# A change to a kernel

A Trainium2 kernel in Tile for eight cores. Each change is traced through the code before it is run; then its result is given, and at the end why.

## The inputs

From the reference program:

~~~python
kernel_name = 'mk_seq_postln_d1_jaxref_r4_0ec9a3'
~~~

The reference program's inputs, by name, type and shape, before any split over the cores:

~~~text
L0_attn_hidden_states: bfloat16 [4, 1024, 512]
L0_attn_Wq: bfloat16 [512, 512]
L0_attn_Wk: bfloat16 [512, 512]
L0_attn_Wv: bfloat16 [512, 512]
L0_attn_Wo: bfloat16 [512, 512]
L0_attn_learnable_bias: bfloat16 [32, 256]
L0_attn_softmax_offset: bfloat16 [32]
L0_ffn_weight: bfloat16 [512, 512]
L0_ffn_bias: bfloat16 [512]
~~~

## The kernel

This version passes the check below. Lines that stand in the diff are not repeated here, as marked.

~~~python
import numpy as np
import ml_dtypes
import concourse.bass as bass
import concourse.tile as tile
from concourse import mybir
F32 = mybir.dt.float32
BF = mybir.dt.bfloat16
U32 = mybir.dt.uint32
ACT = mybir.ActivationFunctionType
ALU = mybir.AluOpType
AX = mybir.AxisListType
# ... lines 12 to 23 stand in the diff
    half = HD // 2
    inv = 1.0 / 10000.0 ** (np.arange(half, dtype=np.float32) / half)
    fr = np.outer(np.arange(S, dtype=np.float32), inv.astype(np.float32))
    c, s = np.cos(fr), np.sin(fr)
    p = np.arange(128) % HD
    cos = c[:, p % half].T
    sin = (np.where(p < half, -1.0, 1.0)[None, :] * s[:, p % half]).T
    cs = np.stack([cos, sin], axis=1)
# ... lines 32 to 41 stand in the diff
    wq, wk, wv, wo = (ins["L0_attn_W" + c] for c in "qkvo")
# ... lines 43 to 67 stand in the diff
        lbt = ctile([H, 256], BF, "lbt")
# ... lines 69 to 118 stand in the diff
        nc.sync.dma_start(out=wfr[:], in_=wf[:, :])
        fbias = ctile([128, 512], BF, "fbias")
# ... lines 121 to 139 stand in the diff
                out=am[:], in_=src.rearrange("p (g k) -> p g k", k=32), axis=AX.X,
                op=ALU.max, apply_absolute_value=True,
            )
            nc.vector.tensor_scalar_max(am[:], am[:], 1.1754943508222875e-38)
            sc = pool.tile([P, 16], F32, name="q_sc")
            nc.vector.tensor_scalar(
                out=sc[:].bitcast(U32), in0=am[:].bitcast(U32), scalar1=0x7F800000,
                scalar2=None, op0=ALU.bitwise_and,
            )
            s4 = pool.tile([P, 16], F32, name="q_s4")
            hi = pool.tile([P, 16], F32, name="q_hi")
            lo = pool.tile([P, 16], F32, name="q_lo")
            nc.vector.tensor_scalar_mul(s4[:], sc[:], 0.25)
            nc.vector.tensor_scalar_mul(hi[:], sc[:], 1.5)
            nc.vector.tensor_scalar_mul(lo[:], sc[:], -1.5)
            e = pool.tile([P, 512], F32, name="q_e")
            nc.vector.tensor_scalar(
                out=e[:].bitcast(U32), in0=src.bitcast(U32), scalar1=0x7F800000,
                scalar2=None, op0=ALU.bitwise_and,
            )
            g = lambda ap: ap.rearrange("p (g k) -> p g k", k=32)
            b = lambda ap: ap.unsqueeze(2).to_broadcast([P, 16, 32])
            nc.vector.tensor_tensor(out=g(e[:]), in0=g(e[:]), in1=b(s4[:]), op=ALU.max)
            r = pool.tile([P, 512], F32, name="q_r")
            C = 1.5 * 2.0**22
            nc.vector.scalar_tensor_tensor(out=r[:], in0=e[:], scalar=C, in1=src, op0=ALU.mult, op1=ALU.add)
            nc.vector.scalar_tensor_tensor(out=r[:], in0=e[:], scalar=-C, in1=r[:], op0=ALU.mult, op1=ALU.add)
            nc.vector.tensor_tensor(out=g(r[:]), in0=g(r[:]), in1=b(hi[:]), op=ALU.min)
            nc.vector.tensor_tensor(out=g(outt), in0=g(r[:]), in1=b(lo[:]), op=ALU.max)
        wfT = ctile([128, 8, 4, 64], BF, "wfT")
        def ffn_weight():
            wff = wk2.tile([64, 512], F32, name="x1")
            nc.gpsimd.tensor_copy(wff[:], wfr[:])
            wfq = wk2.tile([64, 512], BF, name="aq")
            quant(wff[:], wfq[:], wk2, 64)
            yield
            wfT_m = ctile([128, 4, 64], BF, "wfT_m")
            pt = ps_m.tile([128, 4, 64], BF, name="misc")
            for k in range(4):
                nc.tensor.transpose(pt[:, k, :], wfq[:, 128 * k : 128 * k + 128], ident[0:64, 0:64])
            nc.vector.tensor_copy(wfT_m[:], pt[:])
            with tc.collective(replica_groups=GROUPS, shared_outs=[wfT[:]], sems=1) as cc:
                (recv,) = cc.sems
                inc = cc.remote_dma_broadcast_einops(
                    wfT[:].rearrange("p s k n -> p s (k n)"),
# ... lines 185 to 381 stand in the diff
            mv = wk2.tile([128, 2], F32, name="bmv")
            nc.vector.bn_aggr(mv[:], st[:])
            ve = wk2.tile([128, 1], F32, name="ve")
            nc.gpsimd.tensor_scalar_add(ve[:], mv[:, 1:2], 1e-5)
            rs = wk2.tile([128, 1], F32, name="rs")
            nc.gpsimd.tensor_tensor(out=rs[:], in0=ve[:], in1=mhalf[:], op=ALU.pow)
# ... lines 388 to 394 stand in the diff
            y = wk2.tile([128, 512], F32, name="y")
            nc.vector.tensor_tensor(out=y[:], in0=ps[:], in1=xq[:, t, :], op=ALU.add)
            x1 = wk2.tile([128, 512], F32, name="x1")
            layernorm(y, x1[:])
            yield
            z = wk2.tile([128, 512], F32, name="z")
            nc.gpsimd.tensor_tensor(out=z[:], in0=x1[:], in1=fbias[:], op=ALU.add)
            a = wk2.tile([128, 512], BF, name="aq")
            quant(x1[:], a[:], wk2, 128)
            yield
            pt = ps_m.tile([128, 4, 128], BF, name="misc")
            for k in range(4):
                nc.tensor.transpose(pt[:, k, :], a[:, 128 * k : 128 * k + 128], ident)
            aT = wk2.tile([128, 4, 128], BF, name="aT")
            nc.vector.tensor_copy(aT[:], pt[:])
            ps = ps_m.tile([128, 512], F32, name="misc")
            for k in range(4):
                nc.tensor.matmul(ps[:], lhsT=aT[:, k, :], rhs=wfT[:, :, k, :], start=(k == 0), stop=(k == 3))
            y2 = wk2.tile([128, 512], F32, name="y2")
            nc.vector.tensor_tensor(out=y2[:], in0=ps[:], in1=z[:], op=ALU.add)
            yield
            mine = wk2.tile([128, 512], BF, name="mine")
            layernorm(y2, mine[:])
            every = wk2.tile([128, 8, 512], BF, name="every")
            with tc.collective(replica_groups=GROUPS, shared_outs=[every[:]], sems=1) as cc:
# ... lines 420 to 450 stand in the diff
~~~

## The check

Each version is built for the chip and then run in the instruction-level simulator with its race detector on. The run must end, and the outputs must be finite and agree with the reference within bounds. A version can fail by a data race, a semaphore race, a deadlock, NaN or inf, wrong values, a read of memory that it has not written, or a refusal by the build. The simulator fills memory that was never written with NaN and refuses most reads of bytes that still belong to an earlier tile. Tile gives a tile its slot at its first write; tiles of one tag take their slots in the order in which the code first writes them, while other ready work may be reordered; a deadlock over slots is found when the kernel is built.

## Change 1, to the kernel above

~~~diff
--- before.py
+++ after.py
@@ -12,12 +12,18 @@
 GROUPS = [list(range(8))]
 S = 1024
 D = 512
-H = 32
+H = 16
 HD = 16
 NT = 4
+S_BUFS, O_BUFS, M_BUFS = 3, 1, 1
 def input_shard_spec():
     return {
         "L0_attn_hidden_states": (("core_a", "core_b"), None, None),
+        "L0_attn_Wq": ("hbm", None),
+        "L0_attn_Wk": ("hbm", None),
+        "L0_attn_Wv": ("hbm", None),
+        "L0_attn_learnable_bias": ("hbm", None),
+        "L0_attn_softmax_offset": ("hbm",),
         "L0_ffn_weight": (("core_a", "core_b", "hbm"), None),
     }
 def _tables():
@@ -32,10 +38,12 @@
     ident = np.eye(128)
     swap = np.zeros((128, 128))
     swap[np.arange(128), np.arange(128) ^ 8] = 1.0
-    mats = np.stack([ident, swap], axis=1)
-    bf = ml_dtypes.bfloat16
-    csr = cs.reshape(128, 2, 8, 128)[:, :, :, ::-1].reshape(128, 2, S)
-    return np.ascontiguousarray(csr).astype(bf), np.ascontiguousarray(mats).astype(bf)
+    mats = np.stack([ident, swap, ident[::-1]], axis=1)
+    mask = np.zeros((128, 8, 128))
+    for h in range(8):
+        mask[16 * h : 16 * h + 16, h, :] = 1.0
+    f = lambda a: np.ascontiguousarray(a).astype(ml_dtypes.bfloat16)
+    return f(cs), f(mats), f(mask)
 def kernel(tc: tile.TileContext, ins: dict, outs: list) -> None:
     nc = tc.nc
     x = ins["L0_attn_hidden_states"]
@@ -43,25 +51,23 @@
     lb, off = ins["L0_attn_learnable_bias"], ins["L0_attn_softmax_offset"]
     wf, fb = ins["L0_ffn_weight"], ins["L0_ffn_bias"]
     out = outs[0]
-    csr_np, mats_np = _tables()
-    csr_d = nc.inline_tensor(csr_np, name="roper")
-    qm_np = np.zeros((128, 2), np.float32)
-    pp = np.arange(128) % 32
-    qm_np[:, 0] = np.where(pp < 16, 0.25, 0.0)
-    qm_np[:, 1] = np.where(pp >= 16, 0.25, 0.0)
-    qm_d = nc.inline_tensor(qm_np, name="qm_tab")
+    cs_np, mats_np, mask_np = _tables()
+    cs_d = nc.inline_tensor(cs_np, name="rope_tab")
     mats_d = nc.inline_tensor(mats_np, name="mats_tab")
+    mask_d = nc.inline_tensor(mask_np, name="mask_tab")
     pid = nc.partition_id()
     par = pid % 2
+    bat = pid // 2
     from contextlib import ExitStack
     with ExitStack() as ctx:
         cst = ctx.enter_context(tc.sbuf_pool(name="cst", bufs=1))
         wk2 = ctx.enter_context(tc.sbuf_pool(name="wk2", bufs=2))
-        wk3 = ctx.enter_context(tc.sbuf_pool(name="wk3", bufs=3))
-        ps_s = ctx.enter_context(tc.psum_pool(name="ps_s", bufs=2))
-        ps_o = ctx.enter_context(tc.psum_pool(name="ps_o", bufs=2))
-        ps_m = ctx.enter_context(tc.psum_pool(name="ps_m", bufs=2))
-        dram = nc.dram_tensor("epad_d", [H, 704], BF)
+        ppool = ctx.enter_context(tc.sbuf_pool(name="ppool", bufs=8))
+        ps_s = ctx.enter_context(tc.psum_pool(name="ps_s", bufs=S_BUFS))
+        ps_o = ctx.enter_context(tc.psum_pool(name="ps_o", bufs=O_BUFS))
+        ps_m = ctx.enter_context(tc.psum_pool(name="ps_m", bufs=M_BUFS))
+        ROWL = 512
+        epad = nc.dram_tensor("epad_d", [H, ROWL], BF)
         def ctile(shape, dt, name):
             return cst.tile(shape, dt, name=name)
         xr = x[0]
@@ -69,50 +75,45 @@
         nc.scalar.dma_start(out=lbt[:], in_=lb[:, :])
         offb = ctile([128, H], BF, "offb")
         nc.scalar.dma_start(out=offb[:], in_=off[:].unsqueeze(0).to_broadcast([128, H]))
-        qmask = ctile([128, 2], F32, "qmask")
-        nc.scalar.dma_start(out=qmask[:], in_=qm_d[:, :])
-        wkT = ctile([128, 4, 512], BF, "wkT")
-        wqT = ctile([128, 4, 512], BF, "wqT")
-        wvT = ctile([128, 4, 512], BF, "wvT")
+        wkT = ctile([128, 4, 256], BF, "wkT")
+        wqT = ctile([128, 4, 256], BF, "wqT")
+        wvT = ctile([128, 4, 256], BF, "wvT")
         woT = ctile([128, 4, 512], BF, "woT")
         xT = [ctile([128, 4, 256], BF, f"xT{t}") for t in range(NT)]
         cs = ctile([128, 2, S], BF, "cs")
-        mats = ctile([128, 2, 128], BF, "mats")
-        ident, swap = mats[:, 0, :], mats[:, 1, :]
+        mats = ctile([128, 3, 128], BF, "mats")
+        mask = ctile([128, 8, 128], BF, "mask")
+        ident, swap, flip = mats[:, 0, :], mats[:, 1, :], mats[:, 2, :]
         nc.sync.dma_start_transpose(out=xT[0][:], in_=xr[0:256, :])
         nc.sync.dma_start_transpose(out=wkT[:], in_=wk[:, :])
         nc.scalar.dma_start(out=mats[:], in_=mats_d[:, :, :])
-        nc.scalar.dma_start(out=cs[:], in_=csr_d[:, :, :])
+        nc.scalar.dma_start(out=cs[:, :, 0:256], in_=cs_d[:, :, 0:256])
         nc.sync.dma_start_transpose(out=wqT[:], in_=wq[:, :])
+        nc.scalar.dma_start(out=mask[:], in_=mask_d[:, :, :])
         nc.sync.dma_start_transpose(out=wvT[:], in_=wv[:, :])
         warm = ctile([128, 512], BF, "warm")
         nc.gpsimd.memset(warm[:], 0.0)
         wps = ps_s.tile([128, 2, 512], F32, name="S")
         for i in range(9):
             nc.tensor.matmul(wps[:, i % 2, :], lhsT=warm[:, 0:128], rhs=warm[:], start=True, stop=True)
-        ROWL = 640
         ev = ctile([H, ROWL], BF, "ev")
-        nc.vector.memset(ev[:, 0:191], 0.0)
-        nc.vector.memset(ev[:, 447:ROWL], 1.0)
-        nc.scalar.activation(ev[:, 191:447], lbt[:], ACT.Exp)
+        nc.vector.memset(ev[:, 0:128], 1.0)
+        nc.vector.memset(ev[:, 384:ROWL], 0.0)
+        nc.scalar.activation(ev[:, 128:384], lbt[:, ::-1], ACT.Exp)
         expoff = ctile([128, H], F32, "expoff")
         nc.scalar.activation(expoff[:], offb[:], ACT.Exp)
-        epad = dram
-        nc.sync.dma_start(out=epad[:, bass.ds((1 - par) * 64, ROWL)], in_=ev[:])
+        nc.scalar.dma_start(out=epad[:, :], in_=ev[:])
         eb = ctile([128, H, 384], BF, "eb")
         for h0 in range(0, H, 8):
             base = epad[:, :]
-            ebr = wk2.tile([128, 8, 320], BF, name="ebr")
-            nc.gpsimd.dma_start(
-                out=ebr[:],
-                in_=bass.AP(tensor=base.tensor, offset=base.offset + h0 * 704 + 128,
-                            ap=[[1, 128], [704, 8], [1, 320]]),
+            nc.scalar.dma_start(
+                out=eb[:, h0 : h0 + 8, :],
+                in_=bass.AP(tensor=base.tensor, offset=base.offset + h0 * ROWL,
+                            ap=[[1, 128], [ROWL, 8], [1, 384]]),
             )
-            ev6 = eb[:, h0 : h0 + 8, :].rearrange("p h (d u r) -> p h d u r", u=2, r=64)
-            for d in range(3):
-                for u in range(2):
-                    nc.gpsimd.tensor_copy(ev6[:, :, d, u, :], ebr[:, :, 128 * d : 128 * d + 64])
-        for t in range(1, NT):
+        nc.sync.dma_start_transpose(out=xT[1][:], in_=xr[256:512, :])
+        nc.sync.dma_start(out=cs[:, :, 256:S], in_=cs_d[:, :, 256:S])
+        for t in range(2, NT):
             nc.sync.dma_start_transpose(out=xT[t][:], in_=xr[256 * t : 256 * t + 256, :])
         nc.sync.dma_start_transpose(out=woT[:], in_=wo[:, :])
         wfr = ctile([64, 512], BF, "wfr")
@@ -121,19 +122,10 @@
         nc.sync.dma_start(out=fbias[:], in_=fb[:].unsqueeze(0).to_broadcast([128, 512]))
         xq = ctile([128, NT, 512], BF, "xq")
         for t in range(NT):
-            for a in range(2):
-                src = xr[128 * (2 * t + a) : 128 * (2 * t + a) + 128, :]
-                nc.sync.dma_start(
-                    out=xq[64 * a : 64 * a + 64, t, :], in_=src[bass.ds(par * 64, 64), :]
-                )
+            src = xr[256 * t : 256 * t + 256, :]
+            nc.sync.dma_start(out=xq[:, t, :], in_=src[bass.ds(par * 128, 128), :])
         mhalf = ctile([128, 1], F32, "mhalf")
         nc.vector.memset(mhalf[:], -0.5)
-        csq = ctile([128, 2, NT, 128], BF, "csq")
-        for i in range(2):
-            nc.vector.tensor_copy(
-                csq[:, i].rearrange("p t (a r) -> p (t a) r", r=64),
-                cs[:, i].rearrange("p (n q) -> p n q", q=128)[:, :, bass.ds((1 - par) * 64, 64)][:, :, ::-1],
-            )
         def quant(src, outt, pool, P):
             am = pool.tile([P, 16], F32, name="q_am")
             nc.vector.tensor_reduce(
@@ -185,197 +177,152 @@
                     wfT_m[:].rearrange("p k n -> p (k n)"), remote_sem=recv, repeat="R p f -> S p R f")
                 cc.wait_inc(recv, inc, acquire=[wfT[:]])
             yield
-        NP = 6
-        pt0 = [ctile([128, 4, 256], BF, f"pz{i}") for i in range(2)]
-        pbd = [ctile([128, 2, 512], BF, f"pb{i}") for i in range(NP)]
-        for tz in pt0 + pbd:
-            nc.gpsimd.memset(tz[:, :, 0:64], 0.0)
-        kT = [ctile([128, 4, 256], BF, f"kT{t}") for t in range(NT)]
-        qT = [[ctile([128, 4, 128], BF, f"qT{t}_{e}") for e in range(2)] for t in range(NT)]
-        V = [ctile([128, H, 17], BF, f"V{j}") for j in range(8)]
-        for j in range(8):
-            nc.gpsimd.memset(V[j][:, :, 16:17], 1.0)
-        def rope(t, ps, cosv, sinv, c, outs_):
-            kb = wk2.tile([128, 512], BF, name="kb")
-            nc.scalar.copy(kb[:], ps)
-            ps2 = ps_m.tile([128, 512], F32, name="misc")
-            nc.tensor.matmul(ps2[:], lhsT=swap, rhs=kb[:], start=True, stop=True)
-            m1 = wk2.tile([128, 512], BF, name="m1")
-            m2 = wk2.tile([128, 512], BF, name="m2")
-            v = lambda t_: t_[:].rearrange("p (c r) -> p c r", c=c)
-            eng = nc.vector if t < 2 else nc.gpsimd
-            eng.tensor_tensor(out=v(m1), in0=v(kb), in1=cosv, op=ALU.mult)
-            nc.vector.tensor_tensor(out=v(m2), in0=v(ps2), in1=sinv, op=ALU.mult)
-            eng.tensor_tensor(out=outs_, in0=v(m1), in1=v(m2), op=ALU.add)
+        kT = [ctile([128, 2, 256], BF, f"kT{t}") for t in range(NT)]
+        qm = [ctile([128, 2, 8, 128], BF, f"qm{n}") for n in range(8)]
+        for n in range(2, 8):
+            nc.gpsimd.memset(qm[n][:], 0.0)
+        V = [ctile([128, 2, H, 17], BF, f"V{t}") for t in range(NT)]
+        for t in range(NT):
+            nc.gpsimd.memset(V[t][:, :, :, 16:17], 1.0)
         def proj(t):
             if t == 0:
                 sa = ps_s.tile([128, 2, 512], F32, name="S")
-                sb = ps_s.tile([128, 2, 512], F32, name="S")
-                pss = iter([sa[:, 0, :], sa[:, 1, :], sb[:, 0, :], sb[:, 1, :]])
+                pss = iter([sa[:, 0, :], sa[:, 1, :]])
             def mps():
                 if t == 0:
                     r = next(pss, None)
                     if r is not None:
                         return r
                 return ps_m.tile([128, 512], F32, name="misc")[:]
-            xTr = wk2.tile([128, 4, 256], BF, name="xTr")
-            ceng = nc.vector if t == 0 else nc.gpsimd
-            for a in range(2):
-                ceng.tensor_copy(
-                    xTr[:, :, 128 * a : 128 * a + 128], xT[t][:, :, 128 * a : 128 * a + 128][:, :, ::-1])
-            xqT = wk2.tile([128, 4, 2, 64], BF, name="xqT")
-            nc.vector.tensor_copy(
-                xqT[:],
-                xT[t][:].rearrange("p k (n q) -> p k n q", q=128)[:, :, :, bass.ds(par * 64, 64)],
-            )
-            yield
-            def kproj(cp):
+            csv = [cs[:, i : i + 1, 256 * t : 256 * t + 256].to_broadcast([128, 2, 256]) for i in range(2)]
+            def project(wT):
                 ps = mps()
-                for c2 in range(2):
-                    c = 2 * cp + c2
+                for c in range(2):
                     for k in range(4):
                         nc.tensor.matmul(
-                            ps[:, 256 * c2 : 256 * c2 + 256],
-                            lhsT=wkT[:, k, 128 * c : 128 * c + 128],
-                            rhs=xTr[:, k, :], start=(k == 0), stop=(k == 3),
-                        )
-                tb = lambda i: cs[:, i : i + 1, 256 * t : 256 * t + 256].to_broadcast([128, 2, 256])
-                rope(t, ps, tb(0), tb(1), 2, kT[t][:, 2 * cp : 2 * cp + 2, :])
-            def qproj():
-                ps = mps()
-                for c in range(4):
-                    for k in range(4):
-                        nc.tensor.matmul(
-                            ps[:, 128 * c : 128 * c + 128],
-                            lhsT=wqT[:, k, 128 * c : 128 * c + 128],
-                            rhs=xqT[:, k, :, :].rearrange("p a r -> p (a r)"), start=(k == 0), stop=(k == 3),
-                        )
-                qr = wk2.tile([128, 4, 128], BF, name="qr")
-                tb = lambda i: csq[:, i, t : t + 1, :].to_broadcast([128, 4, 128])
-                rope(t, ps, tb(0), tb(1), 4, qr[:])
-                for e in range(2):
-                    nc.vector.tensor_scalar_mul(qT[t][e][:], qr[:], qmask[:, e : e + 1])
-            def vproj(j):
-                ps = mps()
+                            ps[:, 256 * c : 256 * c + 256], lhsT=wT[:, k, 128 * c : 128 * c + 128],
+                            rhs=xT[t][:, k, :], start=(k == 0), stop=(k == 3))
+                    if c == 0:
+                        yield None
+                kb = wk2.tile([128, 2, 256], BF, name="kb")
+                nc.scalar.copy(kb[:].rearrange("p c r -> p (c r)"), ps)
+                if t == 0:
+                    nc.tensor.matmul(ps, lhsT=swap, rhs=kb[:].rearrange("p c r -> p (c r)"), start=True, stop=True)
+                    sw = ps.rearrange("p (c r) -> p c r", c=2)
+                else:
+                    sw_t = wk2.tile([128, 2, 256], BF, name="ksw")
+                    for g in range(16):
+                        q = g ^ 1
+                        nc.sync.dma_start(out=sw_t[8 * g : 8 * g + 8], in_=kb[8 * q : 8 * q + 8])
+                    sw = sw_t[:]
+                yield kb, sw
+            def rope(kb, sw, dst):
+                m1 = wk2.tile([128, 2, 256], BF, name="m1")
+                m2 = wk2.tile([128, 2, 256], BF, name="m2")
+                eng = nc.vector if t == 0 else nc.gpsimd
+                eng.tensor_tensor(out=m1[:], in0=kb[:], in1=csv[0], op=ALU.mult)
+                nc.vector.tensor_tensor(out=m2[:], in0=sw, in1=csv[1], op=ALU.mult)
+                nc.vector.tensor_tensor(out=dst, in0=m1[:], in1=m2[:], op=ALU.add)
+            for kv in project(wqT):
+                if kv is None:
+                    yield
+            qk_, qs_ = kv
+            yield
+            for kv in project(wkT):
+                if kv is None:
+                    yield
+            kk_, ks_ = kv
+            yield
+            qr = wk2.tile([128, 2, 2, 128], BF, name="qr")
+            rope(qk_, qs_, qr[:].rearrange("p c a r -> p c (a r)"))
+            rope(kk_, ks_, kT[t][:])
+            for a in range(2):
+                n = 2 * t + a
+                nc.vector.tensor_tensor(
+                    out=qm[n][:], in0=qr[:, :, a, ::-1].unsqueeze(2).to_broadcast([128, 2, 8, 128]),
+                    in1=mask[:].unsqueeze(1).to_broadcast([128, 2, 8, 128]), op=ALU.mult)
+            yield
+            ps = mps()
+            for a in range(2):
                 for k in range(4):
                     nc.tensor.matmul(
-                        ps, lhsT=xTr[:, k, 128 * (j % 2) : 128 * (j % 2) + 128],
-                        rhs=wvT[:, k, :], start=(k == 0), stop=(k == 3),
-                    )
-                vsrc = ps.rearrange("p (h d) -> p h d", d=16)
-                if t < 2:
-                    nc.scalar.copy(V[j][:, :, 0:16], vsrc)
-                else:
-                    nc.vector.tensor_copy(V[j][:, :, 0:16], vsrc)
-            kproj(0)
-            yield
-            qproj()
-            yield
-            vproj(2 * t)
-            yield
-            vproj(2 * t + 1)
-            yield
-            kproj(1)
-            yield
-        def qk(dst, ch, rg, e, t, jb, n0, nn):
-            nc.tensor.matmul(
-                dst,
-                lhsT=kT[jb // 2][32 * rg : 32 * rg + 32, ch, 128 * (jb % 2) : 128 * (jb % 2) + 128],
-                rhs=qT[t][e][32 * rg : 32 * rg + 32, ch, 64 * n0 : 64 * n0 + 64 * nn],
-                start=True, stop=True,
-            )
-        cnt = [0, 0]
-        attnTs = [ctile([128, 4, 128], BF, f"attnT{t}") for t in range(NT)]
-        den_all = ctile([128, NT, H], F32, "den_all")
-        def attention(t):
-            attn = wk2.tile([128, 512], BF, name="attn")
-            attnT = attnTs[t]
-            for half in range(2):
-                O = ps_o.tile([128, 16, 17], F32, name="O")
-                for ch in (2 * half, 2 * half + 1):
-                    def pv(hl, slots):
-                        for i, (ap, jb) in enumerate(slots):
-                            nc.tensor.matmul(
-                                O[:, hl % 16, :], lhsT=ap, rhs=V[jb][:, hl, :],
-                                start=(i == 0), stop=(i == len(slots) - 1),
-                            )
-                    if t == 0:
-                        for g in range(2):
-                            st = ps_s.tile([128, 2, 512], F32, name="S")
-                            for e in range(2):
-                                for b in range(2):
-                                    qk(st[:, b, 192 * e : 192 * e + 64], ch, 2 * g + b, e, 0, 1, 1, 1)
-                                    qk(st[:, b, 192 * e + 64 : 192 * e + 192], ch, 2 * g + b, e, 0, 0, 0, 2)
-                            P = pt0[cnt[0] % 2]
-                            cnt[0] += 1
-                            nc.scalar.activation(
-                                P[:, :, 64:256].rearrange("p (b e) c -> p b e c", e=2),
-                                st[:, :, 0:384].rearrange("p b (e c) -> p b e c", e=2), ACT.Exp)
-                            h0 = 8 * ch + 4 * g
-                            nc.vector.tensor_tensor(
-                                out=P[:, :, 64:256], in0=P[:, :, 64:256],
-                                in1=eb[:, h0 : h0 + 4, 0:192], op=ALU.mult)
-                            for b in range(2):
-                                for e in range(2):
-                                    i = 2 * b + e
-                                    pv(h0 + i, [(P[:, i, 0:128], 1), (P[:, i, 128:256], 0)])
-                            yield
-                        continue
-                    rest = {}
-                    for g in range(2):
-                        if t == 2:
-                            st = ps_s.tile([128, 2, 512], F32, name="S")
-                            for e in range(2):
-                                for b in range(2):
-                                    for i, jb in enumerate((1, 0)):
-                                        qk(st[:, b, 256 * e + 128 * i : 256 * e + 128 * i + 128], ch, 2 * g + b, e, t, jb, 0, 2)
-                            R = wk3.tile([128, 2, 512], BF, name="R")
-                            nc.scalar.activation(R[:], st[:], ACT.Exp)
-                            for b in range(2):
-                                for e in range(2):
-                                    rest[2 * g + b, e] = [(R[:, b, 256 * e + 128 * i : 256 * e + 128 * i + 128], jb) for i, jb in enumerate((1, 0))]
-                        for e in range(2):
-                            if t == 3:
-                                st = ps_s.tile([128, 2, 512], F32, name="S")
-                                for b in range(2):
-                                    for i, jb in enumerate((3, 2, 1, 0)):
-                                        qk(st[:, b, 128 * i : 128 * i + 128], ch, 2 * g + b, e, t, jb, 0, 2)
-                                R = wk3.tile([128, 2, 512], BF, name="R")
-                                nc.scalar.activation(R[:], st[:], ACT.Exp)
-                                for b in range(2):
-                                    rest[2 * g + b, e] = [(R[:, b, 128 * i : 128 * i + 128], jb) for i, jb in enumerate((3, 2, 1, 0))]
-                            st = ps_s.tile([128, 2, 512], F32, name="S")
-                            for b in range(2):
-                                rg = 2 * g + b
-                                qk(st[:, b, 0:64], ch, rg, e, t, 2 * t + 1, 1, 1)
-                                for i, jb in enumerate((2 * t, 2 * t - 1, 2 * t - 2)):
-                                    qk(st[:, b, 64 + 128 * i : 192 + 128 * i], ch, rg, e, t, jb, 0, 2)
-                            P = pbd[cnt[1] % NP]
-                            cnt[1] += 1
-                            nc.scalar.activation(P[:, :, 64:512], st[:, :, 0:448], ACT.Exp)
-                            h0 = 8 * ch + 4 * g + e
-                            nc.vector.tensor_tensor(
-                                out=P[:, :, 64:448], in0=P[:, :, 64:448],
-                                in1=eb[:, h0 : h0 + 3 : 2, :], op=ALU.mult)
-                            for b in range(2):
-                                rg = 2 * g + b
-                                slots = rest.get((rg, e), []) + [
-                                    (P[:, b, 128 * i : 128 * i + 128], jb)
-                                    for i, jb in enumerate((2 * t + 1, 2 * t, 2 * t - 1, 2 * t - 2))
-                                ]
-                                pv(8 * ch + 2 * rg + e, slots)
-                            yield
-                dn = den_all[:, t, 16 * half : 16 * half + 16]
-                nc.vector.tensor_tensor(out=dn, in0=O[:, :, 16], in1=expoff[:, 16 * half : 16 * half + 16], op=ALU.add)
-                rc = wk2.tile([128, 16], F32, name="rc")
+                        ps[:, 256 * a : 256 * a + 256], lhsT=xT[t][:, k, 128 * a : 128 * a + 128],
+                        rhs=wvT[:, k, :], start=(k == 0), stop=(k == 3))
+            nc.vector.tensor_copy(
+                V[t][:, :, :, 0:16], ps.rearrange("p (a h d) -> p a h d", a=2, d=16))
+            yield
+        den_all = ctile([128, 8, H], F32, "den_all")
+        mine_a = [ctile([128, 2, 2, 128], BF, f"mine_a{t}") for t in range(NT)]
+        every_a = [ctile([128, 8, 512], BF, f"every_a{t}") for t in range(NT)]
+        LAG = 3
+        def tile_units(n):
+            units = [(jb, ch) for jb in range(n, -1, -1) for ch in range(2)]
+            if n == 7:
+                pass
+            return units
+        def attention():
+            pend = []
+            Os = {}
+            def finish(n):
+                O = Os.pop(n)
+                t, a = divmod(n, 2)
+                dn = den_all[:, n, :]
+                nc.vector.tensor_tensor(out=dn, in0=O[:, :, 16], in1=expoff[:], op=ALU.add)
+                rc = wk2.tile([128, H], F32, name="rc")
                 nc.vector.reciprocal(rc[:], dn)
+                attn = wk2.tile([128, 256], BF, name="attn")
                 nc.vector.tensor_tensor(
-                    out=attn[:, 256 * half : 256 * half + 256].rearrange("p (h d) -> p h d", d=16),
-                    in0=O[:, :, 0:16], in1=rc[:].unsqueeze(2).to_broadcast([128, 16, 16]), op=ALU.mult)
-                pt = ps_m.tile([128, 2, 128], BF, name="misc")
+                    out=attn[:].rearrange("p (h d) -> p h d", d=16),
+                    in0=O[:, :, 0:16], in1=rc[:].unsqueeze(2).to_broadcast([128, H, 16]), op=ALU.mult)
+                pt = ps_m.tile([128, 2, 128], F32, name="misc")
                 for k in range(2):
-                    nc.tensor.transpose(pt[:, k, :], attn[:, 256 * half + 128 * k : 256 * half + 128 * k + 128], ident)
-                nc.vector.tensor_copy(attnT[:, 2 * half : 2 * half + 2, :], pt[:])
+                    nc.tensor.matmul(pt[:, k, :], lhsT=attn[:, 128 * k : 128 * k + 128], rhs=flip,
+                                     start=True, stop=True)
+                nc.vector.tensor_copy(mine_a[t][:, a], pt[:])
+                if a == 1:
+                    exchange(t)
+            def pv():
+                n, jb, ch, P, first, last = pend.pop(0)
+                if first and ch == 0:
+                    Os[n] = ps_o.tile([128, H, 17], F32, name="O")
+                O = Os[n]
+                for h in range(8):
+                    nc.tensor.matmul(
+                        O[:, 8 * ch + h, :], lhsT=P[:, h, :], rhs=V[jb // 2][:, jb % 2, 8 * ch + h, :],
+                        start=first and ch == 0 and h == 0, stop=last and ch == 1 and h == 7)
+                if last and ch == 1:
+                    finish(n)
+            for n in range(8):
+                us = tile_units(n)
+                for i, (jb, ch) in enumerate(us):
+                    st = ps_s.tile([128, 2, 512], F32, name="S")
+                    for b in range(2):
+                        nc.tensor.matmul(
+                            st[:, b, :], lhsT=kT[jb // 2][:, ch, 128 * (jb % 2) : 128 * (jb % 2) + 128],
+                            rhs=qm[n][:, ch, 4 * b : 4 * b + 4, :].rearrange("p h r -> p (h r)"),
+                            start=True, stop=True)
+                    P = ppool.tile([128, 8, 128], BF, name="P")
+                    nc.scalar.activation(
+                        P[:].rearrange("p h r -> p (h r)"), st[:].rearrange("p b c -> p (b c)"), ACT.Exp, scale=0.25)
+                    dn = n - jb
+                    if dn < 3:
+                        nc.vector.tensor_tensor(
+                            out=P[:], in0=P[:], in1=eb[:, 8 * ch : 8 * ch + 8, 128 * (2 - dn) : 128 * (2 - dn) + 128],
+                            op=ALU.mult)
+                    pend.append((n, jb, ch, P, i < 2, i >= len(us) - 2))
+                    if len(pend) > LAG:
+                        pv()
+                    yield n
+            while pend:
+                pv()
+            yield 8
+        def exchange(t):
+            with tc.collective(replica_groups=GROUPS, shared_outs=[every_a[t][:]], sems=1) as cc:
+                (recv,) = cc.sems
+                inc = cc.remote_dma_broadcast_einops(
+                    every_a[t][:], mine_a[t][:].rearrange("p a c r -> p (a c r)"),
+                    remote_sem=recv, repeat="R p f -> S p R f")
+                cc.wait_inc(recv, inc, acquire=[every_a[t][:]])
         def layernorm(y, o):
             st = wk2.tile([128, 6], F32, name="bst")
             nc.vector.bn_stats(st[:], y[:])
@@ -388,7 +335,10 @@
             nc.vector.tensor_scalar(out=o, in0=y[:], scalar1=mv[:, 0:1], scalar2=rs[:],
                                     op0=ALU.subtract, op1=ALU.mult)
         def post(t):
-            attnT = attnTs[t]
+            attnT = wk2.tile([128, 4, 128], BF, name="attnT")
+            nc.vector.tensor_copy(
+                attnT[:].rearrange("p (s c) r -> p s (c r)", s=2),
+                every_a[t][:].rearrange("p s (a f) -> p (s a) f", a=2)[:, bass.ds(4 * bat + par, 2, 2), :])
             ps = ps_m.tile([128, 512], F32, name="misc")
             for k in range(4):
                 nc.tensor.matmul(ps[:], lhsT=attnT[:, k, :], rhs=woT[:, k, :], start=(k == 0), stop=(k == 3))
@@ -420,31 +370,31 @@
                 (recv,) = cc.sems
                 inc = cc.remote_dma_broadcast_einops(every[:], mine[:], remote_sem=recv, repeat="R p f -> S p R f")
                 cc.wait_inc(recv, inc, acquire=[every[:]])
-            for a_ in range(2):
-                n = 2 * t + a_
-                for b in range(4):
-                    dst = out[b, 128 * n : 128 * n + 128, :].rearrange("(q r) c -> r q c", q=2)
-                    eng = nc.sync if b % 2 else nc.scalar
-                    eng.dma_start(out=dst, in_=every[64 * a_ : 64 * a_ + 64, 2 * b : 2 * b + 2, :])
-        def run(main, *sides):
-            n_main = {0: 8, 1: 16, 2: 16, 3: 16}[main[1]]
-            steps = []
-            for g, n in sides:
-                steps += [g] * n
-            done = 0
-            for i, _ in enumerate(main[0]):
-                want = (i + 1) * len(steps) // n_main
-                while done < want:
-                    next(steps[done], None)
-                    done += 1
-            for g, _ in sides:
-                for _ in g:
-                    pass
-        for _ in proj(0):
-            pass
-        run((attention(0), 0), (proj(1), 6), (ffn_weight(), 2))
-        run((attention(1), 1), (post(0), 4), (proj(2), 6))
-        run((attention(2), 2), (proj(3), 6), (post(1), 4))
-        run((attention(3), 3), (post(2), 4))
-        for _ in post(3):
-            pass
+            for b in range(4):
+                dst = out[b, 256 * t : 256 * t + 256, :].rearrange("(s p) c -> p s c", s=2)
+                eng = nc.sync if b % 2 else nc.scalar
+                eng.dma_start(out=dst, in_=every[:, 2 * b : 2 * b + 2, :])
+        def drain(g):
+            for _ in g:
+                pass
+        drain(proj(0))
+        sides = {0: [proj(1)], 1: [proj(2), ffn_weight(), post(0)], 2: [proj(3), post(1)], 3: [post(2)]}
+        nsteps = {0: 5, 1: 11, 2: 9, 3: 4}
+        cur, done, cnt, queue = -1, 0, 0, []
+        for n in attention():
+            t = n // 2
+            if t != cur:
+                for g in queue:
+                    drain(g)
+                cur, done, cnt = t, 0, 0
+                queue = list(sides.get(t, []))
+                continue
+            cnt += 1
+            total = 8 * t + 6
+            want = nsteps[t] * (cnt - LAG - 1) // (total - LAG - 1) if t == 3 else -(-cnt * nsteps[t] // total)
+            while done < want and queue:
+                if next(queue[0], "end") == "end":
+                    queue.pop(0)
+                    continue
+                done += 1
+        drain(post(3))
~~~

### Trace

1. The hunks in order.
 - H 32 to 16; new pool counts; five more inputs sharded over "hbm".
 - `_tables`: cs no longer reversed; `mats` gains a flip matrix; `mask` [128,8,128] is new.
 - Pools: wk3 goes, `ppool` (8) comes; PSUM tags S x3, O x1, misc x1; epad is [16,512].
 - Weights become [128,4,256]; cs is loaded in two parts; ev and eb are rebuilt with row length 512.
 - xq takes 128 rows per t; csq is removed.
 - Projection: kT, `qm`, `V` per t, rope swap by DMA for t >= 1.
 - Attention: units (jb, ch), delayed `pv`, `finish`, four `exchange` collectives.
 - `post` builds attnT from `every_a`; output layout and driver loop are new.

2. PSUM. S is 2*512*4 = 4096 bytes, two banks, times 3 = 6. O is 16*17*4 = 1088 bytes, one bank. misc is one bank. The total is 8 of 8, exactly full and legal.

3. SBUF. In cst: weights 6144+4096, xT 8192, cs 4096, mats 768, mask 2048, eb 12288, qm 32768, `every_a` 32768, `mine_a` 4096, kT 4096, V 4352, wfT 4096, xq 4096. The rest (lbt, offb, warm, ev, expoff, wfr, fbias, mhalf, wfT_m, den_all) is about 5.7 KB. Sum: about 129,660 bytes. ppool is 8*2048 = 16,384. One wk2 set: q tags 4416, x1 2048, aq 1024, kb 1024, ksw 1024, m1+m2 2048, qr 1024, rc 64, attn 512, attnT 1024, y 2048, z 2048, aT 1024, y2 2048, mine 1024, every 8192, four small tiles 128: 30,720, twice is 61,440. The total is about 207,490. The Trainium skill's SBUF page gives about 208 KiB usable, 212,992 bytes. About 5.5 KB remain, so it fits.

4. Bias table. `ev` holds 1 in 0:128, exp(lb reversed) in 128:384, 0 in 384:512. The AP gives eb[p,h,u] = ev[h,p+u], highest index 127+383 = 510 < 512. With reversed query r, i-j = 128*dn+127-r-p. The index used is p+128*(2-dn)+r = 383-(i-j). Distance 0 gives 383, which is lb[0]; 255 gives index 128, lb[255]; 256 gives 1; -1 gives 384, zero. Causality and bias agree. For dn >= 3 the distance is at least 257, factor 1, and the multiply is skipped.

5. Rope and masks. The table sign is -1 for p%16 < 8 and the partner is p^8. The DMA `sw_t[8 * g : 8 * g + 8]` from `kb[8 * q : 8 * q + 8]`, q = g^1, makes the same swap, and g 0..15 fills all 128 partitions. For t = 0 the swap matmul overwrites `ps` after the ACT copy reads it, a tracked WAR. `qm` is written in full by [128,2,8,128]; its in0 has three free dims (step, 0, -1), and the skill's DVE state page describes tensor_tensor as three 3-D patterns, with partitions counted separately. Legal. The earlier memset is only overwritten.

6. Scores and O. `st[:, b, :]` has 512 columns, one bank per matmul, and exp reads both banks. O takes `start=first and ch == 0 and h == 0`. Does a single start suffice for 16 column groups? It clears bits over the whole bank for all four quadrants (M = 128). Every other head's first matmul then finds clear bits and overwrites, later ones add. The skill's PSUM page names this idiom for disjoint columns. Units of one n pop in order, and O for n+1 is first written after finish(n) has read O. Same-bank PE writes keep queue order.

7. `finish`. O's partition is reversed query q. flip = ident[::-1] sends q to 127-q, so pt is [feature, token] in true order. bf16 operands go to F32 pt, then `mine_a[t][:, a]`. V keys and kT keys are both unreversed and agree.

8. Is anything read in code order before it is written? proj has 6 yields: q half, q, k half, k, qm, V. Units: n=0 is u0-1, n=1 u2-5, n=2 u6-11, n=3 u12-19. u6 is emitted before the driver sees t = 1 and drains. At u5 cnt = 5, want = ceil(25/6) = 5: the fifth step has written kT[1], qm[2], qm[3]. V[1] comes in the drain after u6, and pv(u6) runs at u9. Safe, with one step to spare nowhere. For t = 1, 11 steps over 13 counts finish proj(2)'s 6 well before u20; for t = 2, 9 steps over 21 counts finish proj(3) before u42.

9. `post(0)` reads every_a0, and exchange(0) is in finish(1), run at u8. post(0) starts at step 9, where ceil(11*cnt/14) = 9, cnt = 11, u17. post(1) starts at step 7, cnt = 15, u35, after finish(3) at u22. post(2): `want` is negative first, reaching 1 at cnt = 11, u53, after finish(5) at u44. post(3) follows the `while pend` flush. wfT is produced by ffn's second step, before post(0) is begun.

10. Can the single misc slot deadlock? At u3 step 3 of proj(1) leaves `ps` with c=0 written and yields; at u4 finish(0) takes pt, tag misc. pt waits for ps to be released, and ps still needs c=1 and its ACT copy, later in the code. Those need only wkT, xT[1] and a kb slot. kb slot 0 holds q; slot 1 held proj(0)'s k, whose rope was traced earlier. None needs pt. They are ready work and may go ahead, so no cycle forms. O's release needs only dn and the attn multiply, not pt. Post's misc tiles are used and released without a yield while held. P with 8 slots exceeds LAG+1 = 4. S is released by its own exp.

11. `exchange`. Each every_a[t] is a separate buffer with its own collective, and source mine_a is 2*2*128 = 512 columns against 512 in the destination. All cores run the same order. In `post`, "(s a)" gives 16 rows; start 4*bat+par is at most 13, the second row 15. Rows are s = 2bat and 2bat+1 with a = par: the pair's two head halves for this core's 128 tokens. xq takes `bass.ds(par * 128, 128)`, the same tokens, and the output rearrange "(s p) c" matches 2b+s.

12. Neighbours. The epad store and loads are both on the scalar queue; issue order is not completion, but Tile tracks the DRAM tensor and inserts the wait. cs is read by t = 0 only in 0:256, and by later t in the second load. DMA transposes all stay on sync. The removed qmask, csq, pz and pb have no remaining reader.

13. Weighing. No fault was followed to a failure. The riskiest access is pt against the half-filled ps in the single misc slot; it closes because the c=1 matmuls depend on nothing behind pt. Next is u6 reading qm[2], closed by want = 5 at cnt 5. Residual doubt lies in the narrow SBUF margin and in how the builder bounds the stepped dynamic slice. The forecast is a pass.

Verdict before the run: it passes the check (chance of passing: 80 in 100).

### Result

The version passed the check.

## Why change 1 passed

A near version read memory that it had not written, or went out of bounds:

~~~text
concourse.bass_interp.WorkerFailure: Worker process crashed during simulation: 3 (exit code 1), 7 (exit code 1)
Worker 3 raised RuntimeError: Attempt to read data for sbuf tensor every_a2_213 (id: 51) accessed memory that's uninitialized
(The other workers' errors are in this exception's `raised`, and on stderr.)
~~~

From that version to this one:

~~~diff
--- before.py
+++ after.py
@@ -392,5 +392,5 @@
             cnt += 1
             total = 8 * t + 6
-            want = -(-cnt * nsteps[t] // total)
+            want = nsteps[t] * (cnt - LAG - 1) // (total - LAG - 1) if t == 3 else -(-cnt * nsteps[t] // total)
             while done < want and queue:
                 if next(queue[0], "end") == "end":
~~~

The tightest place is the order in which the generators emit instructions. `every_a` for t = 2 is filled by `exchange(2)`, called from `finish(5)`. That runs when the last unit of n = 5 (u41) is popped, three units later at u44. `post(2)` reads it in its first step.

In the near version, `want = -(-cnt * nsteps[t] // total)` gives ceil(4/30) = 1 at cnt = 1, which is u43. The copy into `attnT` is therefore emitted one unit before the collective. `wait_inc` holds this core's later accesses of the acquired buffer and not earlier ones, so nothing holds a copy emitted earlier. The message names `every_a2_213` as uninitialized, which fits.

Here, for t == 3, `nsteps[t] * (cnt - LAG - 1) // (total - LAG - 1)` is 4*(cnt-4)//26. It is below 1 through cnt = 10 (24//26 = 0) and is 1 at cnt = 11, u53, nine units after `exchange(2)`.

`post(0)` and `post(1)` keep the old formula in both versions. They are protected by the generators queued before them: they start at u17 and u35, after exchanges at u8 and u22.

The deciding rule is the emission order in the code, with the settled meaning of `wait_inc`; the message confirms the buffer.

On a chip. No chip run of this version is shown, and a pass in the simulator leaves that open.

The trace in hindsight. The forecast was right. Step 9 decided it: it puts `post(2)` at u53 and `exchange(2)` at u44, and both recount correctly. The near run shows that step 13 ranked the `pt`/`ps` slot above the place that actually broke in a sibling version, the start of `post(2)`.

The pass settles the open doubts of step 13: the roughly 5.5 KB of SBUF margin was enough, and the builder accepted `bass.ds(4 * bat + par, 2, 2)`. It also settles the single misc slot of step 10 as free of deadlock in this build. No step's finding rested on left-out lines.

To carry over. When generators are interleaved and a consumer reads a collective's output, compute by hand the unit at which the collective is emitted, including the lag of delayed work, and the first unit at which the consumer can step; `wait_inc` protects only accesses emitted after it.
